# A change to a kernel

A Trainium2 kernel in raw Bass. Each change is traced through the code before it is run; then its result is given, and at the end why.

## The inputs

The reference program's inputs, by name, type and shape:

~~~text
x: float32 [128, 128, 256]
adj: int32 [128, 128, 128]
L0_gnn_W: float32 [256, 256]
L0_gnn_a_src: float32 [4, 64]
L0_gnn_a_dst: float32 [4, 64]
L1_gnn_weight: float32 [3, 256, 256]
L1_gnn_w_ih: float32 [768, 256]
L1_gnn_w_hh: float32 [768, 256]
L1_gnn_b_ih: float32 [768]
L1_gnn_b_hh: float32 [768]
L2_gnn_adj: float32 [1]
L2_gnn_weight: float32 [4, 256, 256]
L2_gnn_bias: float32 [256]
L3_gnn_W: float32 [256, 256]
L3_gnn_a: float32 [1, 512]
~~~

## The kernel

This version passes the check below. Parts that the changes do not touch are left out, as marked.

~~~python
from contextlib import ExitStack
import concourse.bass as bass
from concourse import mybir
F32 = mybir.dt.float32
F32R = mybir.dt.float32r
I32 = mybir.dt.int32
ALU = mybir.AluOpType
ACT = mybir.ActivationFunctionType
AX_X, AX_XY = mybir.AxisListType.X, mybir.AxisListType.XY
P = 128
MASKED = 1.0e30
EPS = 1.0e-5
ALPHA = 0.2
SLOTS = {"light": 4, "adj": 2, "x": 2, "xt": 1, "wh": 2,
         "pre_pen": 1, "rows": 2, "pre_t": 2, "pre_pt": 2, "pre_hn": 1, "pre_y": 1,
         "post_pen": 2, "post_t": 1, "post_pt": 1, "post_hn": 1, "post_y": 1, "x2s": 1, "h1": 1, "mt": 1, "adjt": 2, "x3": 2, "xs": 2,
# ... lines 17 to 24 stand in the diff
    "gru_load": ("adjg",), "gru_turn0": ("light",),
    "gru_agg": ("light",), "gru_turn": ("light",), "gru_fin": ("light", "yf"),
    "prep_hh": ("prep",), "prep_ih": ("prep",), "prep_wl": ("prep",), "prep_w3": ("prep",), "prep_mul": ("prep",),
    "scan": ("scan",), "flag": ("light",),
# ... lines 29 to 37 stand in the diff
        out += ["light", "wh"] if a[2] == 0 else ["light"]
    if name == "att_rows":
        out.append("rows")
    if name == "att_direct" and (a[0] == "pre" or a[2] == 0):
# ... lines 42 to 55 left out
gru_z(-1,1,1)  att_exp(post,-3,1)
gru_in(-1,1,1)
gru_agg(0,0,0)
gru_agg(0,0,1)  att_spread(pre,1,0,0)  att_spread(pre,1,0,1)  att_store(post,-3,0)  rel_norm(-2,0)  att_res(post,-3,1)
# ... lines 60 to 84 stand in the diff
gru_z(-1,2,1)
gru_in(-1,2,1)  att_pt(pre,1,1,0)  att_pt(pre,1,1,1)  post_load(-1,0)  gru_n(-1,2,1)  att_norm(pre,1,0)  att_rows(post,-2,1)
        att_spread(post,-2,1,0)
# ... lines 88 to 233 left out
BLOCKED = 6
TURN = 32
# ... lines 236 to 241 left out
def placed(step, t, halves):
    name, a = step[0], step[1:]
    kind, a = (a[:1], a[1:]) if name.startswith("att") else ((), a)
    k = t + a[0]
    if name.startswith("gru"):
        gone = name in ("gru_turn", "gru_fin", "gru_norm") and (k, a[-1]) in ((0, 0), (halves - 1, 1))
        return [] if gone or not 0 <= k < halves else [(name, k) + a[1:]]
# ... lines 249 to 254 stand in the diff
        name, a = step[0], step[1:]
        at = 1 if name.startswith("att") else 0
        return (name,) + a[:at] + (a[at] + (halves if name.startswith("gru") else 2 * halves - 2),) + a[at + 1:]
    first, last = steps_of(FIRST), [from_end(s) for s in steps_of(LAST)]
# ... lines 259 to 273 left out
def bass_gnn_stack(nc, x, adj, L0_gnn_W, L0_gnn_a_src, L0_gnn_a_dst, L1_gnn_weight, L1_gnn_w_ih,
                   L1_gnn_w_hh, L1_gnn_b_ih, L1_gnn_b_hh, L2_gnn_adj, L2_gnn_weight, L2_gnn_bias,
                   L3_gnn_W, L3_gnn_a, out):
    B, N, D = x.shape
    R = L2_gnn_weight.shape[0]
    H0, F0 = L0_gnn_a_src.shape
    C = D // P
    G3 = 3 * D
    NL = L1_gnn_weight.shape[0]
    HALVES, UNITS = B // 4 + 1, B // 2
    assert N == P and C == 2 and B % 8 == 0 and HALVES >= 10 and R == 4 and NL == 3
    order = program_order(HALVES)
# ... lines 286 to 290 left out
    with ExitStack() as ctx:
        def sb(name, shape, dt=F32):
            return ctx.enter_context(nc.sbuf_tensor(name, shape, dt))
        def sem(name):
            return ctx.enter_context(nc.semaphore(name))
        psum = ctx.enter_context(nc.psum_tensor("psum", [P, 8, 512], F32))
        ident = sb("ident", [P, P])
        whh_h, whh_l = sb("whh_h", [P, C, G3], F32R), sb("whh_l", [P, C, G3], F32R)
        wc_h, wc_l = sb("wc_h", [P, NL, C, G3], F32R), sb("wc_l", [P, NL, C, G3], F32R)
        w0_h, w0_l = sb("w0_h", [P, C, D + 2 * H0], F32R), sb("w0_l", [P, C, D + 2 * H0], F32R)
        w3_h, w3_l = sb("w3_h", [P, C, D + 2], F32R), sb("w3_l", [P, C, D + 2], F32R)
        wr1_h, wr1_l = sb("wr1_h", [P, C, D], F32R), sb("wr1_l", [P, C, D], F32R)
        wrs = sb("wrs", [P, R - 1, C, D])
        bias_rel = sb("bias_rel", [P, D])
        bias_rz = sb("bias_rz", [P, 4])
        bias_hn = sb("bias_hn", [P, 2])
        bias_in = sb("bias_in", [P, 2])
        mhalf = sb("mhalf", [P, 2])
        others = sb("others", [1, 1], I32)
        aug0, aug3 = sb("aug0", [P, C, 2 * H0]), sb("aug3", [P, C, 2])
# ... lines 311 to 329 left out
        adj_t = [sb(f"adj_t{i}", [P, 2 * P]) for i in range(SLOTS["adjt"])]
        hr_t = sb("hr_t", [P, C, 2 * P])
# ... lines 332 to 334 left out
        x3 = [sb(f"x3{i}", [P, 2, D]) for i in range(SLOTS["x3"])]
        out_t, last_hn = sb("out_t", [P, 2, D]), sb("last_hn", [P, 2 * D])
        last_cells = [sb(f"last_{what}0", [P, 2, P]) for what in ("scores", "turned")]
        x1[0], ht[0], y_t[0] = sb("x10", [P, 4, D]), sb("ht0", [P, C, 4 * P]), sb("y_t0", [P, 2, D])
        adj_i = [sb(f"adj_i{i}", [P, 2, P], I32) for i in range(2)]
        xs = [sb(f"x_blocks{i}", [P, C, 2 * P]) for i in range(SLOTS["xs"])]
        xt_f = sb("xt_f", [P, C, 2 * P])
        x_in = [sb(f"x_in{i}", [P, 2, D]) for i in range(2)]
        xt_h, xt_l = sb("xt_h", [P, C, 2 * P], F32R), sb("xt_l", [P, C, 2 * P], F32R)
        wh = [sb(f"wh{i}", [P, 2, D + 2 * H0]) for i in range(2)]
        stats = [sb(f"stats{i}", [P, 2, 6]) for i in range(4)]
        moments = [sb(f"moments{i}", [P, 2, 2]) for i in range(4)]
        rstd = [sb(f"rstd{i}", [P, 2]) for i in range(4)]
        shift = {i: sb(f"shift{i}", [P, 2]) for i in (2, 3)}
# ... lines 349 to 356 left out
        hn = sb("hn", [P, 4, D])
# ... lines 358 to 363 stand in the diff
                self.w_h, self.w_l = w_h, w_l
                cells = heads if heads > 1 else 2
                self.pen = [sb(f"{name}_pen{i}", [P, 2, P]) for i in range(SLOTS[kind + "_pen"])]
# ... lines 367 to 369 left out
                    self.scores = [sb(f"{name}_scores{i}", [P, cells, P]) for i in range(SLOTS[kind + "_t"])]
                    self.turned = [sb(f"{name}_turned{i}", [P, cells, P]) for i in range(SLOTS[kind + "_pt"])]
                    self.hn = sb(f"{name}_hn", [P, 2 * D])
                self.low = [sb(f"{name}_low{i}", [P, cells]) for i in range(SLOTS[kind + "_t"])]
                self.sum, self.inv = (sb(f"{name}_{what}", [P, 2, heads]) for what in ("sum", "inv"))
                self.kept = [nc.dram_tensor(f"{name}_kept{i}", (2, heads, P), F32, kind="Internal").ap() for i in range(2)]
# ... lines 376 to 383 left out
                self.spread = [sem(f"{name}_spread{q}") for q in range(self.qs)]
                self.masked = sem("%s_masked" % name)
                self.leaky = sem("%s_leaky" % name)
                self.shifted = sem("%s_shifted" % name)
                self.prob = sem("%s_prob" % name)
                self.pt_psum = sem("%s_pt_psum" % name)
                self.pt_ready = sem("%s_pt_ready" % name)
                self.pv_psum = sem("%s_pv_psum" % name)
# ... lines 392 to 395 left out
                self.y_ready = sem("%s_y_ready" % name)
                self.pen_ready = sem("%s_pen_ready" % name)
        LAY = {"pre": Layer("pre", "first", H0, w0_h, w0_l), "post": Layer("post", "last", 1, w3_h, w3_l)}
        s_x = [sem(f"x_loaded{i}") for i in range(2)]
        s_xs, s_xturned = [sem(f"x_blocks_loaded{i}") for i in range(2)], sem("x_turned")
        s_adj = [sem(f"adj_loaded{i}") for i in range(2)]
        s_adjg, s_edges, s_adjf = sem("adjg_loaded"), sem("edges_ready"), sem("adjf_ready")
        s_stats, s_mom, s_eps, s_rstd = ([sem(f"{n}{i}") for i in range(4)]
                                         for n in ("stats_ready", "moments_ready", "eps_added", "rstd_ready"))
# ... lines 405 to 410 left out
        s_hr_ps, s_hr, s_yr_ps, s_yr = sem("hr_psum"), sem("hr_ready"), sem("rest_psum"), sem("rest_added")
# ... lines 412 to 416 left out
        s_ph, s_pr, s_pz, s_pi = sem("hn_psum"), sem("r_psum"), sem("z_psum"), sem("in_psum")
        s_hnb, s_r, s_z, s_t1, s_t2, s_n = (sem(n) for n in ("hn_biased", "r_ready", "z_ready", "rh_ready", "cand_sum", "n_ready"))
        s_d, s_e, s_hnew = sem("diff_ready"), sem("zdiff_ready"), sem("h_new")
        s_fin_ps, s_fin_y = sem("final_psum"), sem("final_y")
        s_rested = sem("relations_added")
        s_half = sem("exponent_ready")
        s_stood = sem("waits_stood")
        s_id0, s_id = sem("ident_zeroed"), sem("ident_ready")
        s_w0, s_hh, s_ih, s_wl, s_rest = (sem(f"{n}_loaded") for n in ("w0", "w_hh", "w_ih", "w_layers", "later_weights"))
# ... lines 426 to 430 left out
        s_part = [sem(f"part_loaded{i}") for i in range(SLOTS["scan"])]
        s_scan, s_top, s_top_ps, s_others = sem("parts_scanned"), sem("tops_joined"), sem("top_turned"), sem("others_ready")
        block = ctx.enter_context(nc.Block())
        LIGHT, PREP = psum[:, 0:4, :], psum[:, 4:8, :]
        PIECES = [s for s in order if s[0] in ("prep_hh", "prep_ih", "prep_wl", "prep_w3", "prep_mul")]
        def prepped(eng, *step):
            eng.wait_ge(s_prep_lo, PIECES.index(step) + 1)
# ... lines 438 to 463 left out
        def ring(resource, *step):
            n = uses[(resource,) + step]
            return n % SLOTS[resource], n // SLOTS[resource]
# ... lines 467 to 472 stand in the diff
        def scores_slot(kind, u, q):
            return slot(kind + "_t", "att_spread" if u in ROWED[kind] else "att_direct", kind, u, q)
# ... lines 475 to 480 stand in the diff
        def stand(eng):
            eng.sem_inc(s_stood, 1)
        def last_read(resource, name, *a):
            if name.startswith("att"):
                kind, u, q = a[0], a[1], a[2] if len(a) > 2 else 0
                L = LAY[kind]
# ... lines 487 to 502 stand in the diff
            if name == "post_load":
                return {"adj": (LAY["post"].pen_ready, a[0] + 1), "adjf": (s_adjt_ps, a[0] + 1),
                        "post_pen": (LAY["post"].masked, a[0] + 1)}[resource]
# ... lines 506 to 528 left out
        def take(eng, resource, *step):
            n = uses[(resource,) + step]
            if n >= SLOTS[resource]:
                eng.wait_ge(*last_read(resource, *takers[resource][n - SLOTS[resource]]))
            return n % SLOTS[resource]
        def walk(eng, shares):
            for step in order:
                if step[0] in shares:
                    shares[step[0]](*step[1:])
        def t_slots(kind, u):
            return [(scores_slot(kind, u, q if kind == "pre" else 0), h if kind == "pre" else q, q, h)
                    for q in range(2) for h in range(LAY[kind].heads)]
        @block.sync
        def _(sp):
            def load_adj(name, u):
                i = take(sp, "adj", name, u)
                sp.dma_start(adj_i[i][:], adj[2 * u:2 * u + 2].rearrange("g n m -> n g m")).then_inc(s_adj[i], 16)
            def pre_load(u):
# ... lines 547 to 558 stand in the diff
            def load_first():
                sp.dma_start(w0_raw[:], L0_gnn_W.rearrange("(c p) o -> p c o", p=P)).then_inc(s_w0, 16)
            def load_hh():
                sp.dma_start(hh_raw[:], L1_gnn_w_hh.rearrange("(m p) d -> p m d", p=P)).then_inc(s_hh, 16)
            def load_ih():
                sp.dma_start(ih_raw[:], L1_gnn_w_ih.rearrange("(m p) d -> p m d", p=P)).then_inc(s_ih, 16)
            def load_wl():
                sp.dma_start(wl_raw[:], L1_gnn_weight.rearrange("l (c p) e -> p l c e", p=P)).then_inc(s_wl, 16)
            def load_rest():
                sp.dma_start(w3_raw[:], L3_gnn_W.rearrange("(o p) i -> p o i", p=P)).then_inc(s_rest, 16)
                sp.dma_start(wr1_raw[:], L2_gnn_weight[0].rearrange("(c p) o -> p c o", p=P)).then_inc(s_rest, 16)
                sp.dma_start(wrs[:], L2_gnn_weight[1:R].rearrange("r (c p) o -> p r c o", p=P)).then_inc(s_rest, 16)
            def scan(n):
                i = take(sp, "scan", "scan", n)
                size = B // SCANS
                sp.dma_start(parts[i][:], adj[n * size:(n + 1) * size].rearrange("g n m -> n g m")).then_inc(s_part[i], 16)
            def att_rows(kind, u):
                L, i = LAY[kind], slot("rows", "att_rows", kind, u)
                n = rowed(kind, u)
                sp.wait_ge(L.rows_ready, n + 1)
                for spread in L.spread:
                    after(sp, spread, 16 * (n - 1))
                for b in range(P // TURN):
                    rows = score_rows[i][(b + 1) * TURN - L.heads:(b + 1) * TURN]
                    sp.dma_start(L.kept[n % 2][:, :, b * TURN:(b + 1) * TURN].rearrange("q h n -> h q n"), rows).then_inc(L.rows_kept, 16)
            def att_spread(kind, u, q):
                L, i = LAY[kind], rowed(kind, u) % 2
                ti = take(sp, kind + "_t", "att_spread", kind, u, q)
                sp.wait_ge(L.rows_kept, 64 * (rowed(kind, u) + 1))
                n = L.heads if kind == "pre" else 2
# ... lines 589 to 595 stand in the diff
            mm, turn = nc.tensor.matmul, nc.tensor.transpose
            any_other = None
            def learn():
                nonlocal any_other
                pe.wait_ge(s_others, 1)
                any_other = pe.value_load(others[0:1, 0:1], min_val=0, max_val=1)
            def flag():
                i = take(pe, "light", "flag")
                pe.wait_ge(s_top, 1)
                turn(LIGHT[0:1, i, 0:P], top[:], ident[:]).then_inc(s_top_ps, 1)
# ... lines 606 to 620 left out
                turn_rows(take(pe, "prep", "prep_ih", j), ih_raw, j)
            def prep_wl(l):
                pe.wait_ge(s_wl, 16)
                turn_square(take(pe, "prep", "prep_wl", l), wl_raw[:, l])
            def prep_w3():
                pe.wait_ge(s_rest, 48)
                turn_square(take(pe, "prep", "prep_w3"), w3_raw)
            def prep_mul(l, j):
                i = take(pe, "prep", "prep_mul", l, j)
                prepped(pe, "prep_wl", l)
                prepped(pe, "prep_ih", j)
# ... lines 632 to 643 left out
            def att_xt(kind, u):
# ... lines 645 to 647 left out
                if kind == "pre":
                    if u == 0:
                        pe.wait_ge(s_id, 1)
                    xi, rounds = ring("x", "pre_load", u)
                    pe.wait_ge(s_x[xi], 16 * (rounds + 1))
# ... lines 653 to 660 left out
            def att_wh(kind, u, q):
# ... lines 662 to 669 left out
            def att_direct(kind, u, q):
# ... lines 671 to 673 left out
                cells = [(q, h) for h in range(L.heads)] if kind == "pre" else [(0, 0), (1, 0)]
                for k, (g, h) in enumerate(cells):
                    col = D + L.heads + h
# ... lines 677 to 682 stand in the diff
                for k, (ti, at, _, _) in enumerate(cells):
                    last = turn(LIGHT[:, i, k * P:(k + 1) * P], L.scores[ti][:, at, :], ident[:])
                last.then_inc(L.pt_psum, 1)
            def att_pv(kind, u):
                L, i = LAY[kind], take(pe, "light", "att_pv", kind, u)
                w = slot("wh", "att_wh", kind, u, 0)
                pe.wait_ge(L.pt_ready, L.qs * (u + 1))
                for q in range(2):
                    for h in range(L.heads):
                        pi = slot(kind + "_pt", "att_pt", kind, u, q if kind == "pre" else 0)
# ... lines 693 to 695 left out
                last.then_inc(L.pv_psum, 1)
            def rel_adjt(u):
                i = take(pe, "light", "rel_adjt", u)
                pe.wait_ge(s_adjf, u + 1)
                for q in range(2):
                    last = turn(LIGHT[:, i, q * P:(q + 1) * P], adj_f[:, q, :], ident[:])
                last.then_inc(s_adjt_ps, 1)
# ... lines 703 to 708 left out
            def rel_h1(u):
                i = take(pe, "light", "rel_h1", u)
                pe.wait_ge(s_x2, u + 1)
                pe.wait_ge(s_mt1, u + 1)
                neighbours(LIGHT[:, i, :], u, mt1).then_inc(s_h1_ps, 1)
            def rel_y1(u):
# ... lines 715 to 718 left out
                for q in range(2):
                    rows = slice(q * P, (q + 1) * P)
                    last = three(LIGHT[:, i, q * D:(q + 1) * D], [((h1_h[:, c, rows], h1_l[:, c, rows]), (wr1_h[:, c, :], wr1_l[:, c, :]))
                                                                  for c in range(C)])
                last.then_inc(s_y_ps, 1)
            def rel_rest(u):
                i = take(pe, "light", "rel_rest", u)
                if u == 0:
                    pe.wait_ge(s_rest, 48)
                with pe.If(any_other > 0):
                    for r in range(2, R + 1):
                        n = (R - 1) * u + r - 1
                        pe.wait_ge(s_mtr, n)
                        if r > 2:
                            pe.wait_ge(s_yr, n + -1)
                        neighbours(LIGHT[:, i, :], u, mtr).then_inc(s_hr_ps, 1)
                        pe.wait_ge(s_hr, n)
                        for q in range(2):
                            for c in range(C):
                                last = mm(LIGHT[:, i, q * D:(q + 1) * D], hr_t[:, c, q * P:(q + 1) * P], wrs[:, r - 2, c, :],
                                          start=(c == 0), stop=(c == C - 1))
                        last.then_inc(s_yr_ps, 1)
            def gru_turn0(k, c):
                i = take(pe, "light", "gru_turn0", k, c)
                pe.wait_ge(s_x1, units(k)[-1] + 1)
                for q in each(k):
                    last = turn(LIGHT[:, i, q * P:(q + 1) * P], x1[k % 3][:, q, c * P:(c + 1) * P], ident[:])
# ... lines 746 to 766 left out
            def gru_hn(k, l, c):
# ... lines 768 to 775 left out
            def gru_rzh(k, l, c):
                after(pe, s_r, half_of_turn(k, l, c) - 1)
                accumulate(R_PS[:, nodes_of(k)], gate_terms(rows_of(0, c), whh_h, whh_l, ht_h[k % 2], ht_l[k % 2], nodes_of(k)), True, False)
                after(pe, s_z, half_of_turn(k, l, c) - 1)
                accumulate(Z_PS[:, nodes_of(k)], gate_terms(rows_of(1, c), whh_h, whh_l, ht_h[k % 2], ht_l[k % 2], nodes_of(k)), True, False)
            def gru_r(k, l, c):
                if c == 0:
                    pe.wait_ge(s_ag_l, half_of_turn(k, l, 1))
                accumulate(R_PS[:, nodes_of(k)], gate_terms(rows_of(0, c), wc_h[:, l], wc_l[:, l], ag_h, ag_l, nodes_of(k)), False, True).then_inc(s_pr, 1)
            def gru_z(k, l, c):
                accumulate(Z_PS[:, nodes_of(k)], gate_terms(rows_of(1, c), wc_h[:, l], wc_l[:, l], ag_h, ag_l, nodes_of(k)), False, True).then_inc(s_pz, 1)
            def gru_in(k, l, c):
                after(pe, s_t2, half_of_turn(k, l, c) - 1)
                accumulate(IN_PS[:, nodes_of(k)], gate_terms(rows_of(2, c), wc_h[:, l], wc_l[:, l], ag_h, ag_l, nodes_of(k)), True, True).then_inc(s_pi, 1)
# ... lines 790 to 795 left out
            def gru_turn(k, l, hf):
                pe.wait_ge(s_hnew, half_of_turn(k, l, 1))
                turn_back(take(pe, "light", "gru_turn", k, l, hf), k, hf, s_nd_ps)
# ... lines 799 to 807 left out
        def _(act):
            f = nc.scalar.activation
            any_other = None
# ... lines 811 to 818 left out
            def learn():
                nonlocal any_other
                act.wait_ge(s_others, 1)
                any_other = act.value_load(others[0:1, 0:1], min_val=0, max_val=1)
            def prep_first():
                act.wait_ge(s_w0, 16)
                f(w0_h[:, :, 0:D], w0_raw[:], ACT.Copy).then_inc(s_first_hi, 1)
                act.wait_ge(s_first_pr, 4)
                f(w0_h[:, :, D:D + 2 * H0], aug0[:], ACT.Copy).then_inc(s_first_hi, 1)
            def prep_last():
                act.wait_ge(s_rest, 48)
                f(wr1_h[:], wr1_raw[:], ACT.Copy).then_inc(s_last_hi, 1)
                prepped(act, "prep_w3")
                f(w3_h[:, :, 0:D], w3T[:], ACT.Copy).then_inc(s_last_hi, 1)
                act.wait_ge(s_last_pr, 4)
                f(w3_h[:, :, D:D + 2], aug3[:], ACT.Copy).then_inc(s_last_hi, 1)
            def high(dst, src, *step, scale=1.0):
                act.wait_ge(s_prep_ps, PIECES.index(step) + 1)
# ... lines 837 to 849 left out
            def att_xt(kind, u):
# ... lines 851 to 857 stand in the diff
                    src = LIGHT[:, slot("light", "att_xt", kind, u), :]
                f(xt_h[:].rearrange("p c n -> p (c n)"), src, ACT.Copy).then_inc(L.xt_high, 1)
            def att_wh(kind, u, q):
                L, i = LAY[kind], slot("light", "att_wh", kind, u, q)
                if q == 0:
                    take(act, "wh", "att_wh", kind, u, 0)
                w = slot("wh", "att_wh", kind, u, 0)
                act.wait_ge(L.wh_psum, 2 * u + q + 1)
                f(wh[w][:, q, 0:L.cols], LIGHT[:, i, 0:L.cols], ACT.Copy).then_inc(L.wh_ready, 1)
            def att_direct(kind, u, q):
# ... lines 868 to 870 left out
                act.wait_ge(L.sc_psum, DIRECT[kind].index((u, q)) + 1)
                cells = [(q, h) for h in range(L.heads)] if kind == "pre" else [(0, 0), (1, 0)]
                for k, (g, h) in enumerate(cells):
                    f(L.scores[ti][:, k, :], LIGHT[:, i, k * P:(k + 1) * P], ACT.Identity,
                      bias=wh[w][:, g, D + h:D + h + 1]).then_inc(L.shifted, 1)
            def att_scores(kind, u, q):
# ... lines 877 to 881 left out
                for k, (g, h) in enumerate(cells):
                    f(L.scores[ti][:, k, :], L.scores[ti][:, k, :], ACT.Identity, bias=wh[w][:, g, D + h:D + h + 1]).then_inc(L.shifted, 1)
            def att_prob(kind, u):
                L = LAY[kind]
                after(act, L.inv_ready, u)
                for ti, at, q, h in t_slots(kind, u):
                    if at == 0:
                        act.wait_ge(L.masked, L.qs * u + (q if L.qs == 2 else 0) + 1)
                    f(L.scores[ti][:, at, :], L.scores[ti][:, at, :], ACT.Exp, bias=L.low[ti][:, at:at + 1], scale=-1.0,
                      accum_out=L.sum[:, q, h:h + 1]).then_inc(L.prob, 1)
            def att_pt(kind, u, q):
                if kind == "pre" and q == 1:
# ... lines 894 to 900 stand in the diff
                L = LAY[kind]
                take(act, kind + "_y", "att_exp", kind, u)
                act.wait_ge(L.hn_ready, u + 1)
                f(y_t[Y_OF[kind]][:].rearrange("p q d -> p (q d)"), L.hn[:], ACT.Exp).then_inc(L.ex_ready, 1)
            def rel_adjt(u):
                i = slot("light", "rel_adjt", u)
                ai = take(act, "adjt", "rel_adjt", u)
                act.wait_ge(s_adjt_ps, u + 1)
                f(adj_t[ai][:], LIGHT[:, i, 0:2 * P], ACT.Copy).then_inc(s_adjt, 1)
            def rel_h1(u):
                i = slot("light", "rel_h1", u)
                take(act, "h1", "rel_h1", u)
                act.wait_ge(s_h1_ps, u + 1)
                f(h1_h[:].rearrange("p c n -> p (c n)"), LIGHT[:, i, :], ACT.Copy).then_inc(s_h1h, 1)
            def rel_rest(u):
                i = slot("light", "rel_rest", u)
                with act.If(any_other > 0):
                    for r in range(2, R + 1):
                        act.wait_ge(s_hr_ps, (R - 1) * u + r - 1)
                        f(hr_t[:].rearrange("p c n -> p (c n)"), LIGHT[:, i, :], ACT.Copy).then_inc(s_hr, 1)
            def gru_turn0(k, c):
                i = slot("light", "gru_turn0", k, c)
                act.wait_ge(s_turn_ps, 2 * k + c + 1)
                f(ht[k % 2][:, c, nodes_of(k)], LIGHT[:, i, nodes_of(k)], ACT.Copy).then_inc(s_ht0, 1)
            def gru_agg(k, l, c):
# ... lines 926 to 929 left out
                f(ag_h[:, c, nodes_of(k)], LIGHT[:, i, nodes_of(k)], ACT.Copy).then_inc(s_ag_h, 1)
            def gru_hn(k, l, c):
                if k == 0 and l == 0:
                    act.wait_ge(s_bias, 4)
                act.wait_ge(s_ph, half_of_turn(k, l, c))
                after(act, s_n, half_of_turn(k, l, c) - 2)
                f(g_hn[c][:, nodes_of(k)], HN_PS[:, nodes_of(k)], ACT.Identity, bias=bias_hn[:, c:c + 1]).then_inc(s_hnb, 1)
            def gru_r(k, l, c):
                act.wait_ge(s_pr, half_of_turn(k, l, c))
                after(act, s_t1, half_of_turn(k, l, c) - 1)
                f(g_r[:, nodes_of(k)], R_PS[:, nodes_of(k)], ACT.Tanh, bias=bias_rz[:, c:c + 1], scale=0.5).then_inc(s_r, 1)
            def gru_z(k, l, c):
                act.wait_ge(s_pz, half_of_turn(k, l, c))
                f(g_z[c][:, nodes_of(k)], Z_PS[:, nodes_of(k)], ACT.Tanh, bias=bias_rz[:, 2 + c:3 + c], scale=0.5).then_inc(s_z, 1)
# ... lines 944 to 947 left out
            def gru_turn(k, l, hf):
                i = slot("light", "gru_turn", k, l, hf)
                if hf == 0 or k == 0:
                    take(act, "nodes", "gru_turn", k, l, hf)
                act.wait_ge(s_nd_ps, turned_back(k, l, hf))
                f(hn[:, 2 * hf:2 * hf + 2, :].rearrange("p q d -> p (q d)"), LIGHT[:, i, :], ACT.Copy).then_inc(s_nd, 1)
# ... lines 954 to 974 left out
        def _(dve):
            tt, stt, ts = nc.vector.tensor_tensor, nc.vector.scalar_tensor_tensor, nc.vector.tensor_scalar
            any_other = None
            def learn():
                nonlocal any_other
                dve.wait_ge(s_others, 1)
                any_other = dve.value_load(others[0:1, 0:1], min_val=0, max_val=1)
            def scan(n):
                i, rounds = ring("scan", "scan", n)
                dve.wait_ge(s_part[i], 16 * (rounds + 1))
                nc.vector.tensor_reduce(tops[:, n:n + 1], parts[i][:], AX_XY, ALU.max).then_inc(s_scan, 1)
            def flag():
# ... lines 987 to 989 left out
                nc.vector.tensor_reduce(topT[:], LIGHT[0:1, slot("light", "flag"), 0:P], AX_X, ALU.max).then_inc(s_top, 1)
                dve.wait_ge(s_top, 2)
                ts(others[:], topT[:], 2.0, None, ALU.is_ge).then_inc(s_others, 1)
            def score_columns(aug, rows, heads, w, scratch, semaphore):
# ... lines 994 to 1000 left out
            def prep_first():
# ... lines 1002 to 1007 left out
                tt(w0_l[:, :, D:D + 2 * H0], aug0[:], w0_h[:, :, D:D + 2 * H0].bitcast(F32), ALU.subtract).then_inc(s_first, 1)
# ... lines 1009 to 1019 left out
            def prep_hh(j):
                i = slot("prep", "prep_hh", j)
                dve.wait_ge(s_prep_hi, PIECES.index(("prep_hh", j)) + 1)
                stt(columns(whh_l, j), bank_columns(i, j), 1.0 if j < C else 0.5, columns(whh_h, j).bitcast(F32),
                    ALU.mult, ALU.subtract).then_inc(s_prep_lo, 1)
            def rest(dst, src, *step):
                dve.wait_ge(s_prep_hi, PIECES.index(step) + 1)
# ... lines 1027 to 1033 left out
            def prep_mul(l, j):
                i = slot("prep", "prep_mul", l, j)
                dve.wait_ge(s_prep_hi, PIECES.index(("prep_mul", l, j)) + 1)
# ... lines 1037 to 1043 left out
                ts(bias_rz[:], bias_rz[:], 0.5, None, ALU.mult).then_inc(s_bias, 1)
            def att_xt(kind, u):
# ... lines 1046 to 1052 stand in the diff
                    src = LIGHT[:, slot("light", "att_xt", kind, u), :]
                dve.wait_ge(L.xt_high, u + 1)
                tt(xt_l[:].rearrange("p c n -> p (c n)"), src, xt_h[:].rearrange("p c n -> p (c n)").bitcast(F32),
                   ALU.subtract).then_inc(L.xt_low, 1)
            def att_rows(kind, u):
                L, r = LAY[kind], take(dve, "rows", "att_rows", kind, u)
                w = slot("wh", "att_wh", kind, u, 0)
                dve.wait_ge(L.wh_ready, 2 * u + 2)
                end = D + 2 * L.heads
                nc.vector.transpose(score_rows[r][:], wh[w][:, :, end - TURN:end]).then_inc(L.rows_ready, 1)
            def att_scores(kind, u, q):
                L = LAY[kind]
                ti = scores_slot(kind, u, q)
                pi = slot(kind + "_pen", kind + "_load", u)
                n = L.heads if kind == "pre" else 2
                scores = L.scores[ti][:, 0:n, :].rearrange("p h n -> p (h n)")
                dve.wait_ge(L.shifted, scores_done(L, u, q))
                stt(scores, scores, 1.0 / ALPHA, scores, ALU.mult, ALU.min).then_inc(L.leaky, 1)
                dve.wait_ge(L.pen_ready, u + 1)
                dve.wait_ge(L.leaky, L.qs * u + q + 1)
# ... lines 1073 to 1077 left out
                                                          accum_out=L.low[ti][:, k:k + 1])
                last.then_inc(L.masked, 1)
# ... lines 1080 to 1090 stand in the diff
                nc.vector.reciprocal(L.inv[:], L.sum[:]).then_inc(L.inv_ready, 1)
                take(dve, kind + "_hn", "att_pv", kind, u)
                dve.wait_ge(L.pv_psum, u + 1)
# ... lines 1094 to 1132 left out
            def rel_h1(u):
                i = slot("light", "rel_h1", u)
                dve.wait_ge(s_h1h, u + 1)
                tt(h1_l[:].rearrange("p c n -> p (c n)"), LIGHT[:, i, :], h1_h[:].rearrange("p c n -> p (c n)").bitcast(F32),
                   ALU.subtract).then_inc(s_h1l, 1)
            def rel_y1(u):
# ... lines 1139 to 1143 left out
                tt(y_t[yi][:], LIGHT[:, i, :].rearrange("p (q d) -> p q d", q=2), x2_b[:], ALU.add).then_inc(s_rel_y, 1)
            def rel_rest(u):
# ... lines 1146 to 1148 left out
                with dve.If(any_other > 0):
                    for r in range(2, R + 1):
                        n = (R - 1) * u + r - 1
                        dve.wait_ge(s_yr_ps, n)
                        tt(y_t[2][:], LIGHT[:, i, :].rearrange("p (q d) -> p q d", q=2), y_t[2][:], ALU.add).then_inc(s_yr, 1)
# ... lines 1154 to 1167 left out
            def gru_z(k, l, c):
                dve.wait_ge(s_hnb, half_of_turn(k, l, c))
                dve.wait_ge(s_r, half_of_turn(k, l, c))
                stt(g_hn[c][:, nodes_of(k)], g_r[:, nodes_of(k)], 1.0, g_hn[c][:, nodes_of(k)], ALU.add, ALU.mult).then_inc(s_t1, 1)
            def gru_in(k, l, c):
                n = half_of_turn(k, l, c)
                dve.wait_ge(s_t1, n)
                dve.wait_ge(s_pi, n)
                tt(g_hn[c][:, nodes_of(k)], IN_PS[:, nodes_of(k)], g_hn[c][:, nodes_of(k)], ALU.add).then_inc(s_t2, 1)
            def gru_new(k, l, c):
# ... lines 1178 to 1184 left out
            def gru_split(k, l):
                dve.wait_ge(s_hnew, half_of_turn(k, l, 1))
                nc.vector.tensor_copy(ht_h[k % 2][:, :, nodes_of(k)], ht[k % 2][:, :, nodes_of(k)]).then_inc(s_ht_h, 1)
# ... lines 1188 to 1202 left out
        def _(pool):
            ts, tt = nc.gpsimd.tensor_scalar, nc.gpsimd.tensor_tensor
            any_other = None
# ... lines 1206 to 1211 left out
            def learn():
                nonlocal any_other
                pool.wait_ge(s_others, 1)
                any_other = pool.value_load(others[0:1, 0:1], min_val=0, max_val=1)
            def load(u, kind):
                L = LAY[kind]
                i, rounds = ring("adj", kind + "_load", u)
# ... lines 1219 to 1223 left out
                pi = take(pool, kind + "_pen", kind + "_load", u)
# ... lines 1225 to 1241 left out
            def rel_rest(u):
# ... lines 1243 to 1260 left out
            def gru_load(k):
# ... lines 1262 to 1266 left out
            def gru_split(k, l):
                pool.wait_ge(s_ht_h, 2 * k + l + 1)
                tt(ht_l[k % 2][:, :, nodes_of(k)], ht[k % 2][:, :, nodes_of(k)], ht_h[k % 2][:, :, nodes_of(k)].bitcast(F32), ALU.subtract).then_inc(s_ht_l, 1)
# ... lines 1270 to 1280 left out
def kernel(**inputs):
# ... lines 1282 to 1287 left out
    for name in _INS:
        a = _np.ascontiguousarray(inputs[name])
        arrays[f"in_{name}_dram"] = a
        args.append(nc.dram_tensor(f"in_{name}_dram", a.shape, _mybir.dt.from_np(a.dtype), kind="ExternalInput").ap())
# ... lines 1292 to 1296 left out
~~~

## The check

Each version is built for the chip and then run in the instruction-level simulator with its race detector on. The run must end, and the outputs must be finite and agree with the reference within bounds. A version can fail by a data race, a semaphore race, a deadlock, NaN or inf, wrong values, a read of memory that it has not written, or a refusal by the build. The simulator fills memory that was never written with NaN and refuses most reads of bytes that still belong to an earlier tile.

## Change 1, to the kernel above

~~~diff
--- before.py
+++ after.py
@@ -17,8 +17,8 @@
          "adjg": 1, "nodes": 1, "agg": 1, "prep": 4, "scan": 3, "adjf": 1, "out": 1, "yr": 1, "yf": 1, "x1": 3}
 TAKES = {
     "pre_load": ("adj", "x", "pre_pen"), "post_load": ("adj", "post_pen", "adjf"),
-    "att_xt": ("xt",), "x_blocks": ("xs",), "att_direct": ("light",),
-    "att_pt": ("light",), "att_pv": ("light",),
+    "att_xt": ("xt",), "x_blocks": ("xs",), "pt_blocks": ("xs",), "att_direct": ("light",),
+    "att_pv": ("light",),
     "rel_adjt": ("light", "adjt"), "rel_bias": ("x2s",), "rel_mask": ("mt",),
     "rel_h1": ("light", "h1"), "rel_y1": ("light", "yr"),
     "rel_rest": ("light",), "rel_norm": ("x3",),
@@ -29,9 +29,13 @@
 }
 def blocked(kind, u):
     return kind == "pre" and u >= BLOCKED
+def scratched(kind, u, q):
+    return kind == "pre" and u >= BLOCKED and q == 1
 def takes(step):
     name, a = step[0], step[1:]
     out = list(TAKES.get(name, ()))
+    if name == "att_pt" and not scratched(*a):
+        out.append("light")
     if name == "att_xt" and not blocked(*a):
         out.append("light")
     if name == "att_wh":
@@ -60,25 +64,25 @@
         att_scores(pre,1,0,0)  att_scores(pre,1,0,1)  pre_load(1,1)
 gru_hn(0,0,0)
 gru_rzh(0,0,0)  gru_n(-1,1,1)  att_xt(post,-2,0)
-gru_r(0,0,0)  att_prob(pre,1,0)  rel_adjt(-2,1)
-gru_z(0,0,0)
+gru_r(0,0,0)  att_prob(pre,1,0)  pt_keep(1,0)  rel_adjt(-2,1)
+gru_z(0,0,0)  pt_blocks(1,0)
 gru_in(0,0,0)
-gru_hn(0,0,1)  att_pt(pre,1,0,0)  att_wh(post,-2,0,0)  gru_new(-1,1,1)  gru_split(-1,1)  att_pt(pre,1,0,1)
+gru_hn(0,0,1)  att_pt(pre,1,0,0)  att_wh(post,-2,0,0)  gru_new(-1,1,1)  gru_split(-1,1)
         att_wh(post,-2,0,1)  att_rows(post,-2,0)  att_spread(post,-2,0,0)  att_xt(pre,1,1)  rel_mask(-2,1)  gru_n(0,0,0)
-gru_rzh(0,0,1)  gru_turn(-1,1,0)  att_pv(pre,1,0)  gru_new(0,0,0)  att_wh(pre,1,1,0)  att_wh(pre,1,1,1)  att_rows(pre,1,1)
-        rel_h1(-2,1)  att_exp(pre,1,0)  gru_turn(-1,1,1)
+gru_rzh(0,0,1)  gru_turn(-1,1,0)  gru_new(0,0,0)  att_wh(pre,1,1,0)  att_wh(pre,1,1,1)  att_rows(pre,1,1)
+        rel_h1(-2,1)  gru_turn(-1,1,1)
 gru_r(0,0,1)  att_norm(post,-3,1)  rel_y1(-2,1)  att_spread(pre,1,1,0)  att_scores(post,-2,0,0)
-gru_z(0,0,1)  rel_rest(-2,1)
-gru_in(0,0,1)
+gru_z(0,0,1)  rel_rest(-2,1)  att_pt(pre,1,0,1)
+gru_in(0,0,1)  att_pv(pre,1,0)  att_exp(pre,1,0)
 gru_agg(-1,2,0)  att_prob(post,-2,0)  att_res(pre,1,0)  att_store(post,-3,1)  gru_n(0,0,1)  rel_norm(-2,1)
 gru_agg(-1,2,1)
 gru_hn(-1,2,0)  att_pt(post,-2,0,0)
 gru_rzh(-1,2,0)  att_xt(post,-2,1)  gru_new(0,0,1)  gru_split(0,0)  att_pv(post,-2,0)  att_spread(pre,1,1,1)
         att_scores(pre,1,1,0)  att_scores(pre,1,1,1)
 gru_r(-1,2,0)
-gru_z(-1,2,0)  att_wh(post,-2,1,0)  att_wh(post,-2,1,1)  att_exp(post,-2,0)  att_prob(pre,1,1)  x_blocks(2,0)  pre_load(2,0)
+gru_z(-1,2,0)  att_wh(post,-2,1,0)  att_wh(post,-2,1,1)  att_exp(post,-2,0)  att_prob(pre,1,1)  pt_keep(1,1)  x_blocks(2,0)  pre_load(2,0)
         gru_n(-1,2,0)
-gru_in(-1,2,0)
+gru_in(-1,2,0)  pt_blocks(1,1)
 gru_hn(-1,2,1)  gru_turn(0,0,0)  gru_turn(0,0,1)  gru_load(1)
 gru_rzh(-1,2,1)  att_res(post,-2,0)  gru_new(-1,2,0)
 gru_r(-1,2,1)
@@ -249,6 +253,8 @@
     u = 2 * k - 1 + a[1]
     if name == "x_blocks" and not blocked("pre", u):
         return []
+    if name in ("pt_keep", "pt_blocks") and not scratched("pre", u, 1):
+        return []
     return [(name,) + kind + (u,) + a[2:]] if 0 <= u < 2 * halves - 2 else []
 def program_order(halves):
     def from_end(step):
@@ -358,6 +364,8 @@
         ag_h, ag_l = sb("ag_h", [P, C, 4 * P], F32R), sb("ag_l", [P, C, 4 * P], F32R)
         score_rows = [sb(f"score_rows{i}", [P, 2, TURN]) for i in range(SLOTS["rows"])]
         Y_OF = {"pre": 0, "post": 1}
+        pt_kept = [nc.dram_tensor(f"pt_kept{i}", (P, H0, P), F32, kind="Internal").ap() for i in range(2)]
+        s_pt_kept = sem("probabilities_kept")
         class Layer:
             def __init__(self, kind, name, heads, w_h, w_l):
                 self.heads, self.f, self.cols, self.qs = heads, D // heads, D + 2 * heads, 2 if heads > 1 else 1
@@ -467,6 +475,7 @@
         def slot(resource, *step):
             return ring(resource, *step)[0]
         ROWED = {kind: [s[2] for s in order if s[:2] == ("att_rows", kind)] for kind in ("pre", "post")}
+        TURNED = [s for s in order if s[0] == "att_xt" and blocked(*s[1:]) or s[0] == "att_pt" and scratched(*s[1:])]
         DIRECT = {kind: [s[2:] for s in order if s[:2] == ("att_direct", kind)] for kind in ("pre", "post")}
         def rowed(kind, u):
             return ROWED[kind].index(u)
@@ -475,6 +484,8 @@
         def scores_done(L, u, q):
             n = L.heads if L.qs == 2 else 2
             return 2 * L.heads * u + n * (q + 1)
+        def turned_on_pe(kind, u, q):
+            return min(u, BLOCKED) + u + q + 1 if kind == "pre" else u + 1
         def after(eng, semaphore, value):
             if value > 0:
                 eng.wait_ge(semaphore, value)
@@ -487,16 +498,18 @@
                 return {
                     ("light", "att_xt"): (L.xt_low, u + 1), ("light", "att_wh"): (L.wh_ready, 2 * u + q + 1),
                     ("rows", "att_rows"): (L.rows_kept, u in ROWED[kind] and 64 * (rowed(kind, u) + 1)),
-                    ("light", "att_direct"): (L.shifted, scores_done(L, u, q)), (kind + "_t", "att_direct"): (L.pt_psum, L.qs * u + q + 1),
+                    ("light", "att_direct"): (L.shifted, scores_done(L, u, q)), (kind + "_t", "att_direct"): (L.pt_psum, turned_on_pe(kind, u, q)),
                     ("light", "att_pt"): (L.pt_ready, L.qs * u + q + 1), ("light", "att_pv"): (L.hn_ready, u + 1),
                     ("xt", "att_xt"): (L.wh_psum, 2 * u + 2), ("wh", "att_wh"): (L.pv_psum, u + 1),
-                    (kind + "_t", "att_spread"): (L.pt_psum, L.qs * u + q + 1), (kind + "_pt", "att_pt"): (L.pv_psum, u + 1),
+                    (kind + "_t", "att_spread"): (s_pt_kept, 16 * (u - BLOCKED + 1)) if scratched(kind, u, q) else (L.pt_psum, turned_on_pe(kind, u, q)), (kind + "_pt", "att_pt"): (L.pv_psum, u + 1),
                     (kind + "_hn", "att_pv"): (L.y_ready, u + 1),
                     ("pre_y", "att_exp"): (s_x1, u + 1), ("post_y", "att_exp"): (s_outn, u + 1),
                     ("out", "att_norm"): (s_out, 16 * (u + 1)), ("x1", "att_norm"): (s_fin_y, units(half_of(u))[-1] + 1),
                 }[resource, name]
             if name == "x_blocks":
-                return s_xturned, a[0] - BLOCKED + 1
+                return s_xturned, TURNED.index(("att_xt", "pre", a[0])) + 1
+            if name == "pt_blocks":
+                return s_xturned, TURNED.index(("att_pt", "pre", a[0], 1)) + 1
             if name == "pre_load":
                 return {"adj": (LAY["pre"].pen_ready, a[0] + 1), "x": (LAY["pre"].min_ready, a[0] + 1),
                         "pre_pen": (LAY["pre"].masked, 2 * a[0] + 2)}[resource]
@@ -547,12 +560,25 @@
                 load_adj("pre_load", u)
                 i = take(sp, "x", "pre_load", u)
                 sp.dma_start(x_in[i][:], x[2 * u:2 * u + 2].rearrange("g n d -> n g d")).then_inc(s_x[i], 16)
+            def pt_keep(u):
+                L = LAY["pre"]
+                sp.wait_ge(L.prob, 2 * L.heads * (u + 1))
+                if scratched("pre", u - 2, 1):
+                    sp.wait_ge(L.pt_ready, 2 * u - 2)
+                sp.dma_start(pt_kept[u % 2], L.scores[scores_slot("pre", u, 1)][:]).then_inc(s_pt_kept, 16)
+            def pt_blocks(u):
+                i = take(sp, "xs", "pt_blocks", u)
+                sp.wait_ge(s_pt_kept, 16 * (u - BLOCKED + 1))
+                blocks = pt_kept[u % 2].rearrange("(b i) h (a j) -> a i h b j", i=TURN, j=TURN)
+                for a in range(P // TURN):
+                    sp.dma_start(xs[i][a * TURN:(a + 1) * TURN].rearrange("i c n -> i (c n)").rearrange("i (h b j) -> i h b j", h=H0, j=TURN),
+                                 blocks[a]).then_inc(s_xs[i], 16)
             def x_blocks(u):
                 i = take(sp, "xs", "x_blocks", u)
-                blocks = x[2 * u:2 * u + 2].rearrange("g (b i) (c f j) -> c f i g b j", i=TURN, f=P // TURN, j=TURN)
-                for c in range(C):
-                    for g in range(P // TURN):
-                        sp.dma_start(xs[i][g * TURN:(g + 1) * TURN, c, :], blocks[c, g].rearrange("i g b j -> i (g b) j")).then_inc(s_xs[i], 16)
+                blocks = x[2 * u:2 * u + 2].rearrange("g (b i) (c f j) -> f i c g b j", i=TURN, f=P // TURN, j=TURN)
+                for f in range(P // TURN):
+                    sp.dma_start(xs[i][f * TURN:(f + 1) * TURN].rearrange("i c (m j) -> i c m j", j=TURN),
+                                 blocks[f].rearrange("i c g b j -> i c (g b) j")).then_inc(s_xs[i], 16)
             def gru_load(k):
                 take(sp, "adjg", "gru_load", k)
                 sp.dma_start(adj_g[:, graphs(k), :], adj[2 * units(k)[0]:2 * units(k)[-1] + 2].rearrange("g n m -> n g m")).then_inc(s_adjg, 16)
@@ -589,7 +615,7 @@
                 kept = L.kept[i][q:q + 1].rearrange("a h n -> a (h n)") if kind == "pre" else L.kept[i].rearrange("q h n -> h (q n)")
                 sp.dma_start(L.scores[ti][:, 0:n, :].rearrange("p h n -> p (h n)"), kept.broadcast_to([P, n * P])).then_inc(L.spread[q], 16)
             walk(sp, {"att_rows": att_rows, "att_spread": att_spread, "load_first": load_first, "load_hh": load_hh, "load_ih": load_ih, "load_wl": load_wl, "load_rest": load_rest,
-                      "scan": scan, "pre_load": pre_load, "x_blocks": x_blocks, "post_load": lambda u: load_adj("post_load", u), "gru_load": gru_load})
+                      "scan": scan, "pre_load": pre_load, "x_blocks": x_blocks, "pt_keep": pt_keep, "pt_blocks": pt_blocks, "post_load": lambda u: load_adj("post_load", u), "gru_load": gru_load})
             sp.wait_ge(s_out, 16 * UNITS)
         @block.tensor
         def _(pe):
@@ -677,6 +703,8 @@
                     last = turn(LIGHT[:, i, k * P:(k + 1) * P], wh[w][:, g, col:col + 1].to_broadcast([P, P]), ident[:])
                 last.then_inc(L.sc_psum, 1)
             def att_pt(kind, u, q):
+                if scratched(kind, u, q):
+                    return
                 L, i = LAY[kind], take(pe, "light", "att_pt", kind, u, q)
                 cells = [s for s in t_slots(kind, u) if kind == "post" or s[2] == q]
                 pe.wait_ge(L.prob, 2 * L.heads * u + (L.heads * (q + 1) if kind == "pre" else 2))
@@ -851,7 +879,7 @@
                 L = LAY[kind]
                 take(act, "xt", "att_xt", kind, u)
                 if blocked(kind, u):
-                    act.wait_ge(s_xturned, u - BLOCKED + 1)
+                    act.wait_ge(s_xturned, TURNED.index(("att_xt", kind, u)) + 1)
                     src = xt_f[:].rearrange("p c n -> p (c n)")
                 else:
                     act.wait_ge(L.xt_psum, u + 1)
@@ -894,7 +922,7 @@
                     return
                 L, i = LAY[kind], slot("light", "att_pt", kind, u, q)
                 pi = take(act, kind + "_pt", "att_pt", kind, u, q)
-                act.wait_ge(L.pt_psum, L.qs * u + q + 1)
+                act.wait_ge(L.pt_psum, turned_on_pe(kind, u, q))
                 n = L.heads if kind == "pre" else 2
                 f(L.turned[pi][:, 0:n, :].rearrange("p h n -> p (h n)"), LIGHT[:, i, 0:n * P], ACT.Copy).then_inc(L.pt_ready, 1)
             def att_exp(kind, u):
@@ -1046,7 +1074,7 @@
                 L = LAY[kind]
                 if blocked(kind, u):
                     i, rounds = ring("xs", "x_blocks", u)
-                    dve.wait_ge(s_xs[i], 128 * (rounds + 1))
+                    dve.wait_ge(s_xs[i], 64 * (rounds + 1))
                     nc.vector.transpose(xt_f[:], xs[i][:]).then_inc(s_xturned, 1)
                     src = xt_f[:].rearrange("p c n -> p (c n)")
                 else:
@@ -1080,11 +1108,20 @@
             def att_pt(kind, u, q):
                 if kind == "post" or q == 0:
                     return
-                L, i = LAY[kind], slot("light", "att_pt", kind, u, q)
+                L = LAY[kind]
                 pi = take(dve, kind + "_pt", "att_pt", kind, u, q)
                 dve.wait_ge(L.pt_ready, 2 * u + 1)
-                dve.wait_ge(L.pt_psum, 2 * u + q + 1)
-                nc.vector.tensor_copy(L.turned[pi][:].rearrange("p h n -> p (h n)"), LIGHT[:, i, :]).then_inc(L.pt_ready, 1)
+                turned = L.turned[pi][:].rearrange("p h n -> p (h n)")
+                if scratched(kind, u, q):
+                    i, rounds = ring("xs", "pt_blocks", u)
+                    dve.wait_ge(s_xs[i], 64 * (rounds + 1))
+                    nc.vector.transpose(turned, xs[i][:].rearrange("p c n -> p (c n)")).then_inc(s_xturned, 1)
+                    dve.wait_ge(s_xturned, TURNED.index(("att_pt", kind, u, q)) + 1)
+                    dve.sem_inc(L.pt_ready, 1)
+                else:
+                    i = slot("light", "att_pt", kind, u, q)
+                    dve.wait_ge(L.pt_psum, 2 * u + q + 1)
+                    nc.vector.tensor_copy(turned, LIGHT[:, i, :]).then_inc(L.pt_ready, 1)
             def att_pv(kind, u):
                 L, i = LAY[kind], slot("light", "att_pv", kind, u)
                 dve.wait_ge(L.prob, 2 * L.heads * (u + 1))
~~~

### Trace

1. Hunks in order.
 - TAKES and takes(): `pt_blocks` joins ring `xs`. `att_pt` takes `light` only when not `scratched` (pre, u >= 6, q == 1).
 - Schedule body: adds `pt_keep` and `pt_blocks`, moves `att_pt(pre,1,0,1)`, `att_pv(pre,1,0)` and `att_exp(pre,1,0)` later.
 - placed(): drops the new steps for u < 6.
 - Storage: `pt_kept` (two DRAM tensors) and `s_pt_kept`.
 - TURNED, `turned_on_pe` and last_read: new counts for `pt_psum` and `s_xturned`.
 - SP: `pt_keep`, `pt_blocks`, and `x_blocks` as 4 DMAs instead of 8.
 - PE: returns early for scratched steps. ACT: counts only. DVE: 64 per round, and a transpose out of `xs` into `L.turned`.

2. Counts of `pt_psum`. For pre units below 6, PE increments twice per unit, and from 6 once. `min(u, BLOCKED) + u + q + 1` gives 12 for (5,1), 13 for (6,0) and 14 for (7,0), which equals the increments. For post it is u + 1, with one increment per unit. These match.

3. Is the 64 on `s_xs` right? Both producers issue P // TURN = 4 DMAs of 16 each, so 64 per use of a slot. `ring` gives rounds = n // 2 over both kinds of step. The next use of the slot is issued only after `take` has waited for the `s_xturned` value of use n-2, and that increment follows DVE's wait on `s_xs`. The full count is awaited, as the Trainium skill's DMA page requires, and no later DMA shares it in flight.

4. Layout of `pt_blocks`. `xs` has C * 2P = 512 columns, and H0 = 4 from `LIGHT[:, i, :]` being copied into `L.turned`. The DMA gives xs[32a+i, 128h+32b+j] = p[32b+i, h, 32a+j]. The Trainium skill says the Vector transpose works on independent 32x32 blocks, so turned[32a+j, 128h+32b+i] = p[32b+i, h, 32a+j], which is the full transpose. The new `x_blocks` gives xs[32f+i, c, 128g+32b+j] = x[g, 32b+i, 128c+32f+j], a layout that also turns correctly. Both have four-dimensional source patterns (i, h, b, j and i, c, (g b), j). The Trainium skill gives no builder limit on DMA dimensions, so a small risk of refusal stays open.

5. Ordering of `pt_kept`. `pt_keep(u)` waits for `L.prob` at 8(u+1), every exponent of unit u. For u >= 8 it waits for `pt_ready` at 2u-2 = 2(u-2)+2, which DVE reaches only after the blocks of u-2 landed and were transposed. `pt_blocks(u)` waits for `s_pt_kept` at 16(u-5). The score slot is freed by the same count. DVE waits for its own `s_xturned` before `dve.sem_inc(L.pt_ready, 1)`, so PE cannot read early. No race here.

6. Ring `xs` on SP. Printed order has `pt_blocks(1,0)`, `att_xt(pre,1,1)`, `att_pt(pre,1,0,1)`, `x_blocks(2,0)`, `pt_blocks(1,1)`. If x_blocks for the odd slot stands early in the body, each n-2 reader comes earlier in the order. Its position is left out.

7. The moves in the schedule. For which rings did `att_pv(pre,1,0)` release something? `("wh", "att_wh"): (L.pv_psum, u + 1)` frees a `wh` slot. `SLOTS["wh"]` is 2, and takes() adds "wh" to every `att_wh` with q == 0, for pre and post alike: `out += ["light", "wh"] if a[2] == 0`. `wh` is one shared pair of tensors.

8. Order of the `wh` takers. In body t the printed ones are `att_wh(post,-2,0,0)`, `att_wh(pre,1,1,0)`, `att_wh(post,-2,1,0)`. Where is the one of the pre unit with a[1] = 0? Its scores stand at `att_scores(pre,1,0,0)`, above `gru_hn(0,0,0)`, so its `att_wh` is before `att_wh(post,-2,0,0)`. For blocked units its `att_xt` reads blocks from `x_blocks(2,0)`, printed after `att_wh(post,-2,1,0)` of the previous body, and `att_wh` follows `att_xt`. The ring therefore runs: post(-2,1) of the previous body, pre(1,0), post(-2,0), pre(1,1), post(-2,1).

9. Numbers for t = 4. pre(1,0) is u = 9, post(-2,0) is u = 3, pre(1,1) is u = 10. If pre 9 is use n, post 3 is n+1 and pre 10 is n+2. Use n+2 has the slot of use n, so ACT's `take(act, "wh", "att_wh", kind, u, 0)` in `att_wh(pre,10,0)` waits for pre `pv_psum` >= 10, the increment of `att_pv(pre,9)`.

10. Before the change, `att_pv(pre,1,0)` stood just before `att_wh(pre,1,1,0)` on the line `gru_rzh(0,0,1)`. Now it stands on `gru_in(0,0,1)`, three lines lower. Can PE still reach it while ACT is blocked? PE walks `att_wh(pre,10,0)`, `att_wh(pre,10,1)`, `rel_h1`, `gru_turn(-1,1,1)`, then `rel_y1`. Call the first `light` use m; the others are m+1, m+2, m+3 and m+4. `light` has 4 slots, so `rel_y1` waits for the release of m, which is `wh_ready` >= 21, the increment of the very ACT copy that is held behind the `wh` wait.

11. Is there a second engine that could release it? `wh_ready` is incremented only in ACT's `att_wh`. Independently, `rel_y1` on PE multiplies `h1_h`, written by ACT's `rel_h1`, which stands after the blocked `att_wh` in ACT's walk. Each engine is in program order through `walk`, so neither passes its wait. `att_pv(pre,9)` is behind `rel_y1` on PE. The cycle is: ACT `att_wh(pre,10,0)` -> PE `att_pv(pre,9)` -> PE `rel_y1` -> ACT `att_wh(pre,10,0)`.

12. Could left-out lines reorder this? FIRST and LAST touch the ends; with HALVES >= 10, t = 4 is a middle body. The code between is partly left out, but the printed rows supply its order.

13. Weighing. Counts, layout and scratch ordering hold. The moved `att_pv` asks ACT to overwrite a `wh` slot whose reader comes later, and this closes a cycle on every schedule once post units exist. A refusal of the four-dimensional DMAs is only a possibility. The forecast is a deadlock.

Verdict before the run: it deadlocks (chance of passing: 6 in 100).

### Result

The version deadlocked.

~~~text
DeadlockException: Deadlock detected!
simulate(): machine quiescent with 9 timeline(s) still parked — deadlock:
  Core 0: ACT waits for PE, PE waits for ACT.
  The program has branches, so an instruction said to be still to come may never run.
  Core 0: ACT is stuck at I-22428 (EventSemaphore, just before kernel.py:894): first_pv_psum (Sem117) is 7 and must be >= 8. PE I-4388 (Matmult, kernel.py:722) would add 1, but comes 61 instructions after I-4316, where PE is stuck; 56 more instructions would add to it.
  Core 0: PE is stuck at I-4316 (EventSemaphore, just before kernel.py:668): first_wh_ready (Sem105) is 16 and must be >= 17. ACT I-22429 (Activation, kernel.py:894) would add 1, but comes 1 instruction after I-22428, where ACT is stuck; 111 more instructions would add to it.
  Core 0: DVE is stuck at I-31108 (StreamTranspose, kernel.py:1090): first_wh_ready (Sem105) is 16 and must be >= 18. ACT I-22429 (Activation, kernel.py:894) would add 1, but comes 1 instruction after I-22428, where ACT is stuck; 111 more instructions would add to it.
  Core 0: PL is stuck at I-42498 (EventSemaphore, just before kernel.py:1267): moments_ready2 (Sem162) is 4 and must be >= 6. DVE I-31151 (BNStatsAggregate, kernel.py:1141) would add 1, but comes 27 instructions after I-31108, where DVE is stuck; 123 more instructions wou
~~~

## Trying a fix

Steps 9 to 11 found it, one body late: at t = 3, ACT's `att_wh(pre,8,0)` needs `first_pv_psum` 8 from `att_pv(pre,7)`, while PE needs `first_wh_ready` 17. `att_pv(pre,1,0)`, after its `att_pt`, must again precede `att_wh(pre,1,1,0)`; a third `wh` tile would need unknown space.

~~~diff
--- before.py
+++ after.py
@@ -70,9 +70,9 @@
 gru_hn(0,0,1)  att_pt(pre,1,0,0)  att_wh(post,-2,0,0)  gru_new(-1,1,1)  gru_split(-1,1)
         att_wh(post,-2,0,1)  att_rows(post,-2,0)  att_spread(post,-2,0,0)  att_xt(pre,1,1)  rel_mask(-2,1)  gru_n(0,0,0)
-gru_rzh(0,0,1)  gru_turn(-1,1,0)  gru_new(0,0,0)  att_wh(pre,1,1,0)  att_wh(pre,1,1,1)  att_rows(pre,1,1)
+gru_rzh(0,0,1)  gru_turn(-1,1,0)  att_pt(pre,1,0,1)  att_pv(pre,1,0)  gru_new(0,0,0)  att_wh(pre,1,1,0)  att_wh(pre,1,1,1)  att_rows(pre,1,1)
         rel_h1(-2,1)  gru_turn(-1,1,1)
 gru_r(0,0,1)  att_norm(post,-3,1)  rel_y1(-2,1)  att_spread(pre,1,1,0)  att_scores(post,-2,0,0)
-gru_z(0,0,1)  rel_rest(-2,1)  att_pt(pre,1,0,1)
-gru_in(0,0,1)  att_pv(pre,1,0)  att_exp(pre,1,0)
+gru_z(0,0,1)  rel_rest(-2,1)
+gru_in(0,0,1)  att_exp(pre,1,0)
 gru_agg(-1,2,0)  att_prob(post,-2,0)  att_res(pre,1,0)  att_store(post,-3,1)  gru_n(0,0,1)  rel_norm(-2,1)
 gru_agg(-1,2,1)
~~~

The `wh` slot is now released by a step that precedes its next taker, so ACT's wait no longer closes the cycle. `att_pt(pre,1,0,1)` still follows `pt_blocks(1,0)` and precedes `att_pv`, and `att_exp` keeps its later place. No tile or count changes. What remains is a fault hidden behind the deadlock: the `xs` ring with the left-out `x_blocks` step, or the end bodies from FIRST and LAST. That risk is moderate. Chance of passing: 80 in 100.

The patched version passed the check.

The run confirms that putting `att_pv(pre,1,0)` ahead of `att_wh(pre,1,1,0)` cures the deadlock, with ring `xs` at two slots; the patched version was not run on a chip. It gives up the later place of `att_pv` and part of that of `att_pt`. "must again precede" is too strong: `att_wh(pre,1,1,...)`, `att_rows(pre,1,1)` and `att_spread(pre,1,1,0)` could instead move behind `att_pv(pre,1,0)`, or that `att_pv` and its `att_pt` could stand right behind `att_wh(pre,1,1,1)`, before any PE step that waits for ACT's copy (both are untested here), or `wh` could get a third tile if the space for it is found.

## Why change 1 failed

The rule is in the code: `walk` takes every engine through one order, and no engine can pass a wait. A step that takes a ring slot may therefore stand before the step that releases it only where the releasing engine can reach that release without the taker's work and without anything that stands behind the taker in its engine's walk. Before the change, `att_pv(pre,1,0)` on the `gru_rzh(0,0,1)` line stood ahead of the taker `att_wh(pre,1,1,0)`, which is enough as long as all that the release waits for stands ahead of the taker too. A chip would be expected to hang too, since neither wait could ever be met (not run).

The trace in hindsight. Steps 7 to 11 decided it and hold: the two-slot `wh` ring, the moved `att_pv`, and the `light` slot held by the blocked ACT copy. The trace worked t = 4, and the run stopped one body earlier. At t = 2 `post(-2,0)` is unit -1 and is dropped, so t = 3 is the first body with three uses in this order.

Step 8 inferred from printed rows where `att_wh(pre,1,0,0)` stands, since its own row is left out, and the message bears it out. Step 4's doubt about refused DMA patterns is settled, because the program built and ran. Step 6's doubt about ring `xs` is settled for the patched version, which passed with two slots.

To carry over. When a reader such as `att_pv` is moved later in a program order shared by several engines, list all takers of each ring it releases, both kinds included. Check that no taker reusing its slot now stands before it while a step that the reader's engine must pass, or that the reader itself waits for, depends on that taker's work or on anything that stands behind the taker in its engine's walk.
